# A change to a kernel

A Trainium2 kernel in Tile for eight cores. Each change is traced through the code before it is run; then its result is given, and at the end why.

## The inputs

From the reference program:

~~~python
kernel_name = 'mk_vit_tower_d1_tok_img768_r4_5b4ac8'
~~~

The reference program's inputs, by name, type and shape, before any split over the cores:

~~~text
x: bfloat16 [64, 3, 224, 224]
L0_tok_W_lin: bfloat16 [192, 768]
L0_tok_b_lin: bfloat16 [192]
L0_tok_cls_token: bfloat16 [1, 192]
L0_attn_Wq: bfloat16 [192, 192]
L0_attn_bq: bfloat16 [192]
L0_attn_Wk: bfloat16 [192, 192]
L0_attn_bk: bfloat16 [192]
L0_attn_Wv: bfloat16 [192, 192]
L0_attn_bv: bfloat16 [192]
L0_ffn_posembed: bfloat16 [16, 192]
L0_ffn_pos_w: bfloat16 [192, 192]
L0_ffn_pos_b: bfloat16 [192]
L0_ffn_gate_w: bfloat16 [192, 192]
L0_ffn_gate_b: bfloat16 [192]
L0_ffn_eg_w: bfloat16 [16, 96, 192]
L0_ffn_eu_w: bfloat16 [16, 96, 192]
L0_ffn_ed_w: bfloat16 [16, 192, 192]
L0_ffn_sg_w: bfloat16 [192, 384]
L0_ffn_su_w: bfloat16 [192, 384]
L0_ffn_sd_w: bfloat16 [384, 192]
L0_ffn_ln_g: bfloat16 [192]
L0_ffn_ln_b: bfloat16 [192]
L0_ffn_m1_w: bfloat16 [192, 192]
L0_ffn_m1_b: bfloat16 [192]
L0_ffn_m2_w: bfloat16 [192, 192]
L0_ffn_m2_b: bfloat16 [192]
~~~

## The kernel

This version passes the check below.

~~~python
import math
import concourse.bass as bass
import concourse.tile as tile
from concourse import mybir
from concourse.masks import make_identity
F32 = mybir.dt.float32
BF = mybir.dt.bfloat16
I32 = mybir.dt.int32
I16 = mybir.dt.int16
ALU = mybir.AluOpType
ACT = mybir.ActivationFunctionType
D = 192
C = 96
NIMG = 8
TOK = 197
T = NIMG * TOK
NT = T // 128
REM = T - NT * 128
E = 16
NLB = E * REM // 128
L0 = REM
PB = 11
HMAX = 13.9
HSTEP = HMAX / (1 << (PB - 1))
KMID = float(1 << 19)
KHALF = 519000.0
MAGIC = 12582912.0
GSHARE = 0.25
KBUFS = 3
XBUFS = 1
def input_shard_spec():
    return {"x": (("core_a", "core_b", "hbm"), None, None, None)}
def _stages(n, keep):
    st = []
    p = 1
    while p < n:
        k = p
        while k >= 1:
            prs = []
            for x in range(n):
                if k == p:
                    ok = (x // k) % 2 == 0
                else:
                    q = x % (2 * p)
                    ok = (q // k) % 2 == 1 and q + k < 2 * p
                if ok and x + k < n:
                    prs.append(x)
            moves = []
            prs = [x for x in prs if x // (2 * p) * 2 * p + p < n]
            if 2 * p > n:
                if k == p // 2:
                    moves = [x for x in prs if x >= keep]
                    prs = [x for x in prs if x < keep]
                elif k == p:
                    prs = [x for x in prs if x < n - p]
                else:
                    prs = [x for x in prs if x + k < n - (p - keep)]
            if prs:
                st.append((k, prs, moves))
            k //= 2
        p *= 2
    live = set(range(keep))
    res = []
    for k, prs, moves in reversed(st):
        both, mx, mn = [], [], []
        after = set(live)
        moves = [x for x in moves if x in live]
        live -= set(moves)
        mvsrc = {x + k for x in moves}
        for x in prs:
            a, b = x in live, (x + k) in live
            if a and b:
                both.append(x)
            elif a:
                mx.append(x)
            elif b:
                mn.append(x)
        for x in both + mx + mn:
            live.add(x)
            live.add(x + k)
        live |= mvsrc
        wrote = set(both) | set(mx) | {x + k for x in both + mn} | set(moves)
        res.append((k, both, mx, mn, sorted(after - wrote), moves))
    return res[::-1]
def _groups(xs):
    xs = sorted(xs)
    runs = []
    for x in xs:
        if runs and runs[-1][0] + runs[-1][1] == x:
            runs[-1][1] += 1
        else:
            runs.append([x, 1])
    def fold(items):
        out = []
        i = 0
        while i < len(items):
            x0, key = items[i]
            n, step = 1, 0
            j = i + 1
            while j < len(items) and items[j][1] == key:
                d = items[j][0] - items[j - 1][0]
                if n == 1:
                    step = d
                elif d != step:
                    break
                n += 1
                j += 1
            out.append((x0, (n, step if n > 1 else 0, key)))
            i = j
        return out
    l1 = fold([(x, r) for x, r in runs])
    l2 = fold(l1)
    res = []
    for x0, (no, so, (nm, sm, r)) in l2:
        res.append((x0, no, so, nm, sm, r))
    return res
STAGES = _stages(D, C)
def _split(both, share):
    n = len(both)
    want = int(n * share + 0.5)
    if want == 0:
        return n
    best = None
    for g in range(max(1, want * 3 // 4), min(n, want * 5 // 4 + 1) + 1):
        cost = len(_groups(both[:n - g])) * 69 + len(_groups(both[n - g:])) * 140 + abs(g - want) * 16
        if best is None or cost < best[0]:
            best = (cost, n - g)
    return best[1]
def _wires(t, g, b, shift=0):
    x0, no, so, nm, sm, r = g
    ap = [list(t.ap[0])]
    if no > 1:
        ap.append([so * b, no])
    if nm > 1:
        ap.append([sm * b, nm])
    ap.append([1, r * b])
    return bass.AP(t.tensor, t.offset + (x0 + shift) * b, ap)
def _plan(share):
    res = []
    for k, both, mx, mn, cp, mv in STAGES:
        nd = _split(both, share) if share > 0 else len(both)
        res.append((k, _groups(both + mx), _groups(both[:nd] + mn), _groups(both[nd:]), _groups(cp), _groups(mv)))
    return res
PLANS = {s: _plan(s) for s in (0.0, GSHARE)}
NST = len(STAGES)
def kernel(tc, ins, outs):
    nc = tc.nc
    out = outs[0]
    from contextlib import ExitStack
    with ExitStack() as es:
        cp = es.enter_context(tc.sbuf_pool(name="const", bufs=1))
        wk = es.enter_context(tc.sbuf_pool(name="work", bufs=2))
        pp = es.enter_context(tc.psum_pool(name="ps", bufs=1))
        def ps(tag, shape, dt=F32, bufs=1):
            return pp.tile(shape, dt, name=tag, tag=tag, bufs=bufs)
        pre_es = ExitStack()
        pre = pre_es.enter_context(tc.sbuf_pool(name="pre", bufs=1))
        ident = cp.tile([128, 128], BF, name="ident")
        make_identity(nc, ident[:])
        identf = cp.tile([128, 128], F32, name="identf")
        nc.vector.tensor_copy(out=identf[:], in_=ident[:])
        def load(name, shape, src, eng=None, dt=BF, pool=None):
            t = (pool or cp).tile(shape, dt, name=name)
            (eng or nc.sync).dma_start(out=t[:], in_=src)
            return t
        kc = "(c p) f -> p c f"
        wl_nat = load("wl_nat", [C, 2, 768], ins["L0_tok_W_lin"].rearrange(kc, p=C), pool=pre)
        wkn = load("wkn", [C, 2, D], ins["L0_attn_Wk"].rearrange(kc, p=C), nc.scalar, pool=pre)
        wvn = load("wvn", [C, 2, D], ins["L0_attn_Wv"].rearrange(kc, p=C), nc.scalar, pool=pre)
        wq1b = pre.tile([C, 2, D + 1], BF, name="wq1b")
        nc.scalar.dma_start(out=wq1b[:, :, 0:D], in_=ins["L0_attn_Wq"].rearrange(kc, p=C))
        with nc.allow_non_contiguous_dma(reason="bias column"):
            nc.scalar.dma_start(out=wq1b[:, :, D:D + 1], in_=ins["L0_attn_bq"].rearrange("(c p o) -> p c o", p=C, o=1))
        wq1 = cp.tile([C, 2, D + 1], F32, name="wq1")
        nc.gpsimd.tensor_copy(out=wq1[:], in_=wq1b[:])
        bc = cp.tile([33, D], BF, name="bc")
        nc.vector.memset(bc[:], 0.0)
        nc.sync.dma_start(out=bc[0:1, :], in_=ins["L0_tok_b_lin"].rearrange("(o f) -> o f", o=1))
        nc.sync.dma_start(out=bc[32:33, :], in_=ins["L0_tok_cls_token"][:, :])
        aux = cp.tile([33, 99], BF, name="aux")
        nc.vector.memset(aux[:], 0.0)
        nc.vector.memset(aux[0:1, 1:99], 1.0)
        nc.vector.memset(aux[32:33, 0:1], 1.0)
        wkvT = cp.tile([C + 1, 2, 2 * D], F32, name="wkvT")
        bkv = pre.tile([C + 1, 2 * D], BF, name="bkv")
        nc.sync.dma_start(out=bkv[C:C + 1, 0:D], in_=ins["L0_attn_bk"].rearrange("(o f) -> o f", o=1))
        nc.sync.dma_start(out=bkv[C:C + 1, D:2 * D], in_=ins["L0_attn_bv"].rearrange("(o f) -> o f", o=1))
        nc.vector.tensor_copy(out=wkvT[C:C + 1, 1, :], in_=bkv[C:C + 1, :])
        wT = cp.tile([C, 8, D], BF, name="wT")
        for c in range(2):
            p = ps("pa", [C, 8, C], BF, 3)
            v = wl_nat[:, c, :].rearrange("p (cs h s) -> p s h cs", h=2, s=8)
            wl_r = pre.tile([C, 8, 2, 48], BF, name="wl_r", bufs=2)
            for h in range(2):
                nc.vector.tensor_copy(out=wl_r[:, :, h, :], in_=v[:, :, h, :])
            for s in range(8):
                nc.tensor.transpose(p[:, s, :], wl_r[:, s, :, :].rearrange("p h c -> p (h c)"), ident[0:C, 0:C])
            nc.vector.tensor_copy(out=wT[:, :, c * C:(c + 1) * C], in_=p[:])
        for wi, wn in enumerate((wkn, wvn)):
            p = ps("pa", [C, 2, D], BF, 3)
            for dc in range(2):
                for ec in range(2):
                    nc.tensor.transpose(p[:, dc, ec * C:(ec + 1) * C], wn[:, ec, dc * C:(dc + 1) * C], ident[0:C, 0:C])
            nc.vector.tensor_copy(out=wkvT[0:C, :, wi * D:(wi + 1) * D], in_=p[:])
        posb = pre.tile([1, D], BF, name="posb")
        nc.scalar.dma_start(out=posb[:], in_=ins["L0_ffn_pos_b"].rearrange("(o f) -> o f", o=1))
        pemb = load("pemb", [E, D], ins["L0_ffn_posembed"][:, :], nc.scalar, pool=pre)
        posw = load("posw", [C, 2, D], ins["L0_ffn_pos_w"].rearrange(kc, p=C), nc.scalar, pool=pre)
        gatew = load("gatew", [C, 2, D], ins["L0_ffn_gate_w"].rearrange(kc, p=C), nc.scalar)
        ones1 = cp.tile([1, 128], BF, name="ones1")
        nc.vector.memset(ones1[:], 1.0)
        p = ps("pa", [C, 2, E], BF, 3)
        for c in range(2):
            nc.tensor.transpose(p[:, c, :], pemb[:, c * C:(c + 1) * C], ident[0:E, 0:E])
        pembT = pre.tile([C, 2, E], BF, name="pembT")
        nc.vector.tensor_copy(out=pembT[:], in_=p[:])
        pl = ps("pa", [E, D], F32, 3)
        for c in range(2):
            nc.tensor.matmul(pl[:], pembT[:, c, :], posw[:, c, :], start=(c == 0), stop=False)
        nc.tensor.matmul(pl[:], ones1[0:1, 0:E], posb[:], start=False, stop=True)
        pmx = pre.tile([E, 1], F32, name="pmx")
        nc.vector.reduce_max(pmx[:], pl[:], axis=mybir.AxisListType.X)
        nc.vector.tensor_scalar(out=pmx[:], in0=pmx[:], scalar1=-1.0, scalar2=None, op0=ALU.mult)
        pe = pre.tile([E, D], F32, name="pe")
        psm = pre.tile([E, 1], F32, name="psm")
        nc.scalar.activation(pe[:], pl[:], ACT.Exp, bias=pmx[:], accum_out=psm[:])
        nc.vector.reciprocal(psm[:], psm[:])
        nc.vector.tensor_scalar(out=pe[:], in0=pe[:], scalar1=psm[:], scalar2=None, op0=ALU.mult)
        pt = ps("pa", [C, 2, E], F32, 3)
        for c in range(2):
            nc.tensor.transpose(pt[:, c, :], pe[:, c * C:(c + 1) * C], identf[0:E, 0:E])
        peT = cp.tile([C, 2, E], F32, name="peT")
        nc.vector.tensor_copy(out=peT[:], in_=pt[:])
        gbr = pre.tile([1, D], BF, name="gbr")
        nc.scalar.dma_start(out=gbr[:], in_=ins["L0_ffn_gate_b"].rearrange("(o f) -> o f", o=1))
        gm = pre.tile([C, 1], F32, name="gm")
        nc.vector.tensor_reduce(gm[:], gatew[:].rearrange("p c f -> p (c f)"), axis=mybir.AxisListType.X, op=ALU.max, apply_absolute_value=True)
        gmT = ps("pa", [1, C], F32, 3)
        nc.tensor.transpose(gmT[:], gm[:], identf[0:C, 0:C])
        g1 = pre.tile([1, 2], F32, name="g1")
        nc.vector.tensor_reduce(g1[:, 0:1], gmT[:], axis=mybir.AxisListType.X, op=ALU.max)
        nc.vector.tensor_reduce(g1[:, 1:2], gbr[:], axis=mybir.AxisListType.X, op=ALU.max, apply_absolute_value=True)
        nc.vector.scalar_tensor_tensor(out=g1[:, 0:1], in0=g1[:, 0:1], scalar=HMAX, in1=g1[:, 1:2], op0=ALU.mult, op1=ALU.add)
        nc.vector.tensor_scalar(out=g1[:, 0:1], in0=g1[:, 0:1], scalar1=1.0 / KHALF, scalar2=1e-20, op0=ALU.mult, op1=ALU.max)
        onesf = pre.tile([1, 128], F32, name="onesf")
        nc.vector.memset(onesf[:], 1.0)
        gpb = ps("pa", [128, 1], F32, 3)
        nc.tensor.matmul(gpb[:], onesf[:], g1[:, 0:1], start=True, stop=True)
        isc = cp.tile([128, 1], F32, name="isc")
        nc.vector.tensor_scalar(out=isc[:], in0=gpb[:], scalar1=1.0 / (1 << PB), scalar2=None, op0=ALU.mult)
        ks = pre.tile([128, 1], F32, name="ks")
        nc.vector.reciprocal(ks[:], gpb[:])
        nc.vector.tensor_scalar(out=peT[:], in0=peT[:], scalar1=ks[0:C, :], scalar2=None, op0=ALU.mult)
        magic = cp.tile([1, 2 * D], BF, name="magic")
        nc.vector.memset(magic[:], MAGIC)
        brow = pre.tile([1, D], F32, name="brow")
        nc.vector.tensor_scalar(out=brow[:], in0=gbr[:], scalar1=ks[0:1, :], scalar2=KMID, op0=ALU.mult, op1=ALU.add)
        gw = cp.tile([C + 1, 2, E, D], F32, name="gw")
        for c in range(2):
            nc.vector.tensor_tensor(
                out=gw[0:C, c, :, :],
                in0=gatew[:, c, :].unsqueeze(1).broadcast_to([C, E, D]),
                in1=peT[:, c, :].unsqueeze(2).broadcast_to([C, E, D]),
                op=ALU.mult,
            )
        for e in range(E):
            nc.scalar.dma_start(out=gw[C:C + 1, 1, e, :], in_=brow[:])
        gf = cp.tile([C + 1, 2, D], F32, name="gf")
        nc.gpsimd.tensor_copy(out=gf[0:C, :, :], in_=gatew[:])
        nc.scalar.dma_start(out=gf[C:C + 1, 1, :], in_=brow[:])
        egw = load("egw", [C, E, D], ins["L0_ffn_eg_w"].rearrange("e p f -> p e f"))
        euw = load("euw", [C, E, D], ins["L0_ffn_eu_w"].rearrange("e p f -> p e f"))
        edw = cp.tile([C, 2, E, D], BF, name="edw")
        for c in range(2):
            nc.sync.dma_start(out=edw[:, c, :, :], in_=ins["L0_ffn_ed_w"][:, c * C:(c + 1) * C, :].rearrange("e p f -> p e f"))
        sgw = load("sgw", [C, 2, 2 * D], ins["L0_ffn_sg_w"].rearrange(kc, p=C))
        suw = load("suw", [C, 2, 2 * D], ins["L0_ffn_su_w"].rearrange(kc, p=C))
        sdw = load("sdw", [C, 4, D], ins["L0_ffn_sd_w"].rearrange(kc, p=C))
        m1w = load("m1w", [C, 2, D], ins["L0_ffn_m1_w"].rearrange(kc, p=C), pool=pre)
        m2w = cp.tile([C + 1, 2, D], BF, name="m2w")
        nc.sync.dma_start(out=m2w[0:C, :, :], in_=ins["L0_ffn_m2_w"].rearrange(kc, p=C))
        nc.sync.dma_start(out=m2w[C:C + 1, 1, :], in_=ins["L0_ffn_m2_b"].rearrange("(o f) -> o f", o=1))
        lng = cp.tile([C, 2], BF, name="lng")
        lnb = cp.tile([C, 2], BF, name="lnb")
        m1b = cp.tile([C, 2], BF, name="m1b")
        with nc.allow_non_contiguous_dma(reason="per-feature vectors"):
            nc.sync.dma_start(out=lng[:], in_=ins["L0_ffn_ln_g"].rearrange("(c p) -> p c", p=C))
            nc.sync.dma_start(out=lnb[:], in_=ins["L0_ffn_ln_b"].rearrange("(c p) -> p c", p=C))
            nc.sync.dma_start(out=m1b[:], in_=ins["L0_ffn_m1_b"].rearrange("(c p) -> p c", p=C))
        m1g = cp.tile([C, 2, D], BF, name="m1g")
        for c in range(2):
            nc.vector.tensor_scalar(out=m1g[:, c, :], in0=m1w[:, c, :], scalar1=lng[:, c:c + 1], scalar2=None, op0=ALU.mult)
        m1bias = cp.tile([C, 2], F32, name="m1bias")
        pb = ps("pa", [C, 2], F32, 3)
        for mc in range(2):
            for c in range(2):
                nc.tensor.matmul(pb[:, mc:mc + 1], m1w[:, c, mc * C:(mc + 1) * C], lnb[:, c:c + 1], start=(c == 0), stop=(c == 1))
        nc.vector.tensor_tensor(out=m1bias[:], in0=pb[:], in1=m1b[:], op=ALU.add)
        nhalf = cp.tile([128, 1], F32, name="nhalf")
        nc.vector.memset(nhalf[:], -0.5)
        def ln_stats(src, m, eps):
            st = wk.tile([128, 6], F32, name="st", bufs=4)
            mv = wk.tile([128, 2], F32, name="mv", bufs=4)
            rs = wk.tile([128, 1], F32, name="rs", bufs=4)
            nb = wk.tile([128, 1], F32, name="nb", bufs=4)
            nc.vector.bn_stats(st[0:m, :], src)
            nc.vector.bn_aggr(mv[0:m, :], st[0:m, :])
            nc.gpsimd.tensor_scalar(out=rs[0:m, :], in0=mv[0:m, 1:2], scalar1=eps, scalar2=None, op0=ALU.add)
            nc.gpsimd.tensor_tensor(out=rs[0:m, :], in0=rs[0:m, :], in1=nhalf[0:m, :], op=ALU.pow)
            nc.vector.scalar_tensor_tensor(out=nb[0:m, :], in0=mv[0:m, 0:1], scalar=-1.0, in1=rs[0:m, :], op0=ALU.mult, op1=ALU.mult)
            return rs, nb
        pre_es.close()
        sp = es.enter_context(tc.sbuf_pool(name="sort", bufs=1))
        x = ins["x"]
        isq = 1.0 / math.sqrt(D)
        hnTs, codes, h2s, hbs, K0s, KFs = {}, {}, {}, {}, {}, {}
        def rows_of(t):
            return REM if t < 0 else 128
        def pieces(g0, m):
            res = []
            a = g0
            while a < g0 + m:
                if a < L0:
                    t, c, e = -1, a, L0
                else:
                    t = (a - L0) // 128
                    c, e = (a - L0) % 128, L0 + (t + 1) * 128
                e = min(e, g0 + m)
                res.append((t, c, a - g0, e - a))
                a = e
            return res
        def slot(t):
            if t not in hnTs:
                nr = rows_of(t)
                sfx = "L" if t < 0 else ""
                nb = 1 if t < 0 else 4
                hnTs[t] = wk.tile([C + 1, 2, nr], F32, name="hnT" + sfx, bufs=nb)
                nc.gpsimd.memset(hnTs[t][C:C + 1, 1, :], 1.0)
                codes[t] = wk.tile([nr, D], I32, name="code" + sfx, bufs=nb)
                h2s[t] = wk.tile([nr, D], F32, name="h2t" + sfx, bufs=1 if t < 0 else 6)
        Xs = {}
        def loadx(n):
            X = wk.tile([C, 16 + 14 * 224], BF, name="X", bufs=XBUFS)
            Xs[n] = X
            nc.gpsimd.memset(X[:, 0:16], 0.0)
            for c in range(3):
                src = x[n, c, :, :].rearrange("(pi si) w -> si pi w", si=16)
                nc.sync.dma_start(out=X[c * 16:c * 16 + 16, 16:].rearrange("p (a w) -> p a w", w=224), in_=src)
                nc.sync.dma_start(
                    out=X[48 + c * 16:64 + c * 16, 16:].rearrange("p (a w) -> p a w", w=224)[:, :, 0:216],
                    in_=src[:, :, 8:224],
                )
        def image(n):
            if n not in Xs:
                loadx(n)
                yield
            X = Xs[n]
            xnT = wk.tile([C + 1, 2, TOK], F32, name="xnT", bufs=1)
            nc.gpsimd.memset(xnT[C:C + 1, 1, :], 1.0)
            hps = [ps("h", [99, D], F32, 2) for _ in range(2)]
            kvs = []
            for k in range(2):
                m = 99 - k
                t0 = 99 * k
                hp = hps[k]
                nc.tensor.matmul(hp[0:m, :], aux[:, k:99], bc[:], start=True, stop=False)
                for s in range(8):
                    o = s + 16 * t0
                    nc.tensor.matmul(hp[0:m, :], X[:, o:o + 16 * (m - 1) + 1:16], wT[:, s, :], start=False, stop=(s == 7))
            yield
            if n + 1 < NIMG and XBUFS > 1:
                loadx(n + 1)
            for k in range(2):
                m = 99 - k
                t0 = 99 * k
                hp = hps[k]
                rs, nb = ln_stats(hp[0:m, :], m, 1e-5)
                yield
                xn = wk.tile([99, D], F32, name="xn", bufs=2)
                nc.scalar.activation(xn[0:m, :], hp[0:m, :], ACT.Identity, bias=nb[0:m, :], scale=rs[0:m, :])
                yield
                tp = ps("pa", [C, 2, 100], F32, 3)
                for c in range(2):
                    nc.tensor.transpose(tp[:, c, 0:m], xn[0:m, c * C:(c + 1) * C], identf[0:m, 0:m])
                yield
                nc.scalar.copy(xnT[0:C, :, t0:t0 + m], tp[:, :, 0:m])
                yield
                kp = ps("pa", [99, 2 * D], F32, 3)
                nc.tensor.matmul(kp[0:m, :], xnT[0:C, 0, t0:t0 + m], wkvT[0:C, 0, :], start=True, stop=False)
                nc.tensor.matmul(kp[0:m, :], xnT[0:C + 1, 1, t0:t0 + m], wkvT[:, 1, :], start=False, stop=True)
                yield
                kv = wk.tile([99, 2 * D], F32, name="kv", bufs=2)
                nc.scalar.copy(kv[0:m, :], kp[0:m, :])
                kvs.append(kv)
            yield
            KV = ps("pa", [C, 2, D], F32, 3)
            for ec in range(2):
                for k in range(2):
                    m = 99 - k
                    nc.tensor.matmul(KV[:, ec, :], kvs[k][0:m, ec * C:(ec + 1) * C], kvs[k][0:m, D:2 * D], start=(k == 0), stop=(k == 1))
            yield
            KVs = wk.tile([C, 2, D], F32, name="KVs", bufs=1)
            nc.scalar.activation(KVs[:], KV[:], ACT.Copy, scale=isq)
            yield
            Mp = ps("pa", [C + 1, 2, D], F32, 3)
            for dc in range(2):
                for ec in range(2):
                    nc.tensor.matmul(Mp[0:C + dc, dc, :], wq1[:, ec, dc * C:dc * C + C + dc], KVs[:, ec, :], start=(ec == 0), stop=(ec == 1))
            yield
            M = wk.tile([C + 1, 2, D], F32, name="M", bufs=1)
            nc.scalar.copy(M[0:C, 0, :], Mp[0:C, 0, :])
            nc.scalar.copy(M[:, 1, :], Mp[:, 1, :])
            yield
            for k in range(2):
                m = 99 - k
                t0 = 99 * k
                hp = hps[k]
                nc.tensor.matmul(hp[0:m, :], xnT[0:C, 0, t0:t0 + m], M[0:C, 0, :], start=False, stop=False, skip_group_check=True)
                nc.tensor.matmul(hp[0:m, :], xnT[:, 1, t0:t0 + m], M[:, 1, :], start=False, stop=True, skip_group_check=True)
            yield
            for k in range(2):
                m = 99 - k
                t0 = 99 * k
                hp = hps[k]
                g0 = n * TOK + t0
                pcs = pieces(g0, m)
                for t, c, o, l in pcs:
                    slot(t)
                rs, nb = ln_stats(hp[0:m, :], m, 1e-5)
                yield
                hn = wk.tile([99, D], F32, name="hn", bufs=2)
                nc.scalar.activation(hn[0:m, :], hp[0:m, :], ACT.Identity, bias=nb[0:m, :], scale=rs[0:m, :])
                h2 = wk.tile([99, D], F32, name="h2", bufs=2)
                nc.scalar.copy(h2[0:m, :], hp[0:m, :])
                yield
                cd = wk.tile([99, D], I32, name="cd", bufs=2)
                nc.scalar.activation(cd[0:m, :], hn[0:m, :], ACT.Copy, scale=1.0 / HSTEP, bias=float(1 << (PB - 1)))
                tp = ps("pa", [C, 2, 100], F32, 3)
                for c in range(2):
                    nc.tensor.transpose(tp[:, c, 0:m], hn[0:m, c * C:(c + 1) * C], identf[0:m, 0:m])
                yield
                for t, c, o, l in pcs:
                    nc.scalar.copy(hnTs[t][0:C, :, c:c + l], tp[:, :, o:o + l])
                    nc.sync.dma_start(out=codes[t][c:c + l, :], in_=cd[o:o + l, :])
                    nc.sync.dma_start(out=h2s[t][c:c + l, :], in_=h2[o:o + l, :])
                yield
        def kgen(t):
            left = t < 0
            hnT = hnTs[t]
            nr = rows_of(t)
            hb = wk.tile([C, 2, 128], BF, name="hb", bufs=4)
            nc.gpsimd.tensor_copy(out=hb[:, :, 0:nr], in_=hnT[0:C, :, :])
            hbs[t] = hb
            yield
            if left:
                K = sp.tile([128, D, NLB], I32, name="KL", bufs=3)
                K0s[t] = K
                lt = sp.tile([128, D * E], F32, name="K", bufs=KBUFS)
                lT = lt[0:C + 1, 0:2 * E * REM].rearrange("p (c e r) -> p c e r", c=2, e=E)
                lrow = lt[:, 1280:1280 + NLB * D].bitcast(I32).rearrange("p (j d) -> p j d", j=NLB)
                for c in range(2):
                    nc.vector.tensor_tensor(
                        out=lT[0:C, c, :, :],
                        in0=hnT[0:C, c, :].unsqueeze(1).broadcast_to([C, E, REM]),
                        in1=peT[:, c, :].unsqueeze(2).broadcast_to([C, E, REM]),
                        op=ALU.mult,
                    )
                nc.gpsimd.memset(lT[C:C + 1, 1, :, :], 1.0)
                for i in range(E):
                    a = i * REM
                    while a < (i + 1) * REM:
                        b = min((i + 1) * REM, (a // 128 + 1) * 128)
                        nc.sync.dma_start(out=lrow[a % 128:a % 128 + b - a, a // 128, :], in_=codes[t][a - i * REM:b - i * REM, :])
                        a = b
                yield
                for j in range(NLB):
                    kp = ps("pa", [128, 2, D], F32, 3)
                    cc = slice(j * 128, j * 128 + 128)
                    l0 = lT[0:C, 0, :, :].rearrange("p e r -> p (e r)")[:, cc]
                    l1 = lT[:, 1, :, :].rearrange("p e r -> p (e r)")[:, cc]
                    nc.tensor.matmul(kp[:, 0, :], l0, gf[0:C, 0, :], start=True, stop=False)
                    nc.tensor.matmul(kp[:, 0, :], l1, gf[:, 1, :], start=False, stop=False)
                    nc.tensor.matmul(kp[:, 0, :], ones1[:], magic[:, 0:D], start=False, stop=True)
                    nc.vector.scalar_tensor_tensor(
                        out=K[:, :, j], in0=kp[:, 0, :].bitcast(I32), scalar=PB, in1=lrow[:, j, :],
                        op0=ALU.logical_shift_left, op1=ALU.bitwise_or)
                    yield
                return
            K = sp.tile([128, D, E], I32, name="K0", bufs=1)
            K0s[t] = K
            prev = None
            for i in range(0, E + 2, 2):
                if i < E:
                    kp = ps("pa", [128, 2, D], F32, 3)
                    nc.tensor.matmul(kp[:], hnT[0:C, 0, :], gw[0:C, 0, i:i + 2, :], start=True, stop=False)
                    nc.tensor.matmul(kp[:], hnT[:, 1, :], gw[:, 1, i:i + 2, :], start=False, stop=False)
                    nc.tensor.matmul(kp[:], ones1[:], magic[:], start=False, stop=True)
                if prev is not None:
                    j, pk = prev
                    cb = codes[t][:].unsqueeze(2).broadcast_to([128, D, 2])
                    pv = pk[:].rearrange("p b w -> p w b")
                    if t <= 0:
                        nc.vector.scalar_tensor_tensor(
                            out=K[:, :, j:j + 2], in0=pk[:].bitcast(I32).rearrange("p b w -> p w b"), scalar=PB, in1=cb,
                            op0=ALU.logical_shift_left, op1=ALU.bitwise_or)
                    else:
                        nc.scalar.activation(K[:, :, j:j + 2], pv, ACT.Copy, scale=float(1 << PB), bias=-MAGIC * (1 << PB))
                        nc.gpsimd.tensor_tensor(out=K[:, :, j:j + 2], in0=K[:, :, j:j + 2], in1=cb, op=ALU.add)
                prev = (i, kp)
                yield
        def sort(t, share):
            left = t < 0
            B = NLB if left else E
            src = K0s.pop(t)
            for si in range(NST):
                k, gmx, gmn, ggp, gcp, gmv = PLANS[share()][si]
                if si == NST - 1:
                    dst = sp.tile([128, C, B], I32, name="KFL" if left else "KF", bufs=1)
                elif left:
                    dst = sp.tile([128, D, B], I32, name="KL", bufs=3)
                else:
                    dst = sp.tile([128, D, B], I32, name="K", bufs=KBUFS)
                sf = src[:].bitcast(F32)
                df = dst[:].bitcast(F32)
                si_, di_ = src[:], dst[:]
                for g in ggp:
                    nc.gpsimd.tensor_tensor(out=_wires(di_, g, B, k), in0=_wires(si_, g, B), in1=_wires(si_, g, B, k), op=ALU.add)
                for g in gmx:
                    nc.vector.tensor_tensor(out=_wires(df, g, B), in0=_wires(sf, g, B), in1=_wires(sf, g, B, k), op=ALU.max)
                for g in gcp:
                    nc.scalar.copy(_wires(df, g, B), _wires(sf, g, B))
                for g in gmv:
                    nc.scalar.copy(_wires(df, g, B), _wires(sf, g, B, k))
                for g in gmn:
                    nc.vector.tensor_tensor(out=_wires(df, g, B, k), in0=_wires(sf, g, B), in1=_wires(sf, g, B, k), op=ALU.min)
                for g in ggp:
                    o = _wires(di_, g, B, k)
                    nc.gpsimd.tensor_tensor(out=o, in0=o, in1=_wires(di_, g, B), op=ALU.subtract)
                src = dst
                if si == NST - 1:
                    KFs[t] = dst
                yield
        def post(t):
            left = t < 0
            B = NLB if left else E
            nrow = rows_of(t)
            cols = slice(0, L0) if left else slice(L0 + t * 128, L0 + t * 128 + 128)
            KF = KFs.pop(t)
            hb = hbs.pop(t)
            nk = wk.tile([128, E], F32, name="nk")
            nc.gpsimd.tensor_scalar(out=nk[:, 0:B], in0=KF[:, 0, :], scalar1=isc[:], scalar2=-1.0, op0=ALU.mult, op1=ALU.mult)
            yield
            ex = wk.tile([128, C, E], BF, name="ex", bufs=1)
            hq = wk.tile([128, C, E], BF, name="hq", bufs=1)
            sm = wk.tile([128, E], F32, name="sm")
            rb = wk.tile([128, E], BF, name="rb")
            for b in range(B):
                nc.scalar.activation(ex[:, :, b], KF[:, :, b], ACT.Exp, bias=nk[:, b:b + 1], scale=isc[:], accum_out=sm[:, b:b + 1])
                if b % 4 == 3:
                    yield
            nc.vector.tensor_scalar(out=KF[:], in0=KF[:], scalar1=(1 << PB) - 1, scalar2=None, op0=ALU.bitwise_and)
            nc.vector.reciprocal(sm[:, 0:B], sm[:, 0:B])
            nc.vector.tensor_copy(out=rb[:, 0:B], in_=sm[:, 0:B])
            yield
            nc.scalar.activation(hq[:, :, 0:B], KF[:], ACT.Copy, scale=HSTEP, bias=-HSTEP * (1 << (PB - 1)))
            nc.vector.tensor_tensor(out=ex[:, :, 0:B], in0=ex[:, :, 0:B], in1=rb[:, 0:B].unsqueeze(1).broadcast_to([128, C, B]), op=ALU.mult)
            yield
            for i in range(4):
                w4 = slice(24 * i, 24 * i + 24)
                nc.gpsimd.tensor_tensor(out=ex[:, w4, 0:B], in0=ex[:, w4, 0:B], in1=hq[:, w4, 0:B], op=ALU.mult)
                yield
            uT = wk.tile([C, E * 128], BF, name="uT", bufs=1)
            for b0 in range(0, B, 8):
                w = min(8, B - b0)
                tp = ps("w", [C, 8, 128], BF, 2)
                for j in range(w):
                    nc.tensor.transpose(tp[:, j, :], ex[:, :, b0 + j], ident[:])
                yield
                nc.scalar.copy(uT[:, b0 * 128:(b0 + w) * 128], tp[:, 0:w, :].rearrange("p a b -> p (a b)"))
            y = ps("y", [128, D], F32, 1)
            sa = wk.tile([C, 4, 128], BF, name="sa", bufs=1)
            su = wk.tile([C, 4, 128], BF, name="su", bufs=1)
            for wi, ww in enumerate((sgw, suw)):
                sps = ps("w", [C, 4, 128], F32, 2)
                for mc in range(4):
                    for c in range(2):
                        nc.tensor.matmul(sps[:, mc, 0:nrow], ww[:, c, mc * C:(mc + 1) * C], hb[:, c, 0:nrow], start=(c == 0), stop=(c == 1))
                yield
                nc.scalar.activation((sa, su)[wi][:, :, 0:nrow], sps[:, :, 0:nrow], (ACT.Silu, ACT.Copy)[wi])
            nc.gpsimd.tensor_tensor(out=sa[:, :, 0:nrow], in0=sa[:, :, 0:nrow], in1=su[:, :, 0:nrow], op=ALU.mult)
            yield
            for mc in range(4):
                nc.tensor.matmul(y[0:nrow, :], sa[:, mc, 0:nrow], sdw[:, mc, :], start=(mc == 0), stop=False)
            gps, avs = {}, {}
            for e in range(E + 2):
                if e < E:
                    gp = ps("w", [C, 4, 128], F32, 2)
                    for wi, ww in enumerate((egw, euw)):
                        for mc in range(2):
                            nc.tensor.matmul(gp[:, 2 * wi + mc, 0:nrow], ww[:, e, mc * C:(mc + 1) * C], uT[:, e * nrow:(e + 1) * nrow], start=True, stop=True)
                    gps[e] = gp
                if 1 <= e <= E:
                    gp = gps.pop(e - 1)
                    sg = wk.tile([C, 2, 128], BF, name="sg", bufs=2)
                    uu = wk.tile([C, 2, 128], BF, name="uu", bufs=2)
                    nc.scalar.activation(sg[:, :, 0:nrow], gp[:, 0:2, 0:nrow], ACT.Silu)
                    nc.scalar.copy(uu[:, :, 0:nrow], gp[:, 2:4, 0:nrow])
                    av = wk.tile([C, 2, 128], BF, name="av", bufs=3)
                    nc.gpsimd.tensor_tensor(out=av[:, :, 0:nrow], in0=sg[:, :, 0:nrow], in1=uu[:, :, 0:nrow], op=ALU.mult)
                    avs[e - 1] = av
                if e >= 2:
                    av = avs.pop(e - 2)
                    for mc in range(2):
                        nc.tensor.matmul(y[0:nrow, :], av[:, mc, 0:nrow], edw[:, mc, e - 2, :], start=False, stop=(e - 2 == E - 1 and mc == 1))
                yield
            rs, nb = ln_stats(y[0:nrow, :], nrow, 1e-6)
            yield
            z = wk.tile([128, D], BF, name="z", bufs=1)
            nc.scalar.activation(z[0:nrow, :], y[0:nrow, :], ACT.Identity, bias=nb[0:nrow, :], scale=rs[0:nrow, :])
            yield
            tp = ps("w", [C, 2, 128], BF, 2)
            for c in range(2):
                nc.tensor.transpose(tp[:, c, 0:nrow], z[0:nrow, c * C:(c + 1) * C], ident[0:nrow, 0:nrow])
            yield
            zT = wk.tile([C, 2, 128], BF, name="zT", bufs=1)
            nc.scalar.copy(zT[:, :, 0:nrow], tp[:, :, 0:nrow])
            yield
            mp = ps("w", [C, 2, 128], F32, 2)
            sT = wk.tile([C + 1, 2, 128], BF, name="sT", bufs=1)
            nc.gpsimd.memset(sT[C:C + 1, 1, :], 1.0)
            for mc in range(2):
                for c in range(2):
                    nc.tensor.matmul(mp[:, mc, 0:nrow], m1g[:, c, mc * C:(mc + 1) * C], zT[:, c, 0:nrow], start=(c == 0), stop=(c == 1))
            yield
            for mc in range(2):
                nc.scalar.activation(sT[0:C, mc, 0:nrow], mp[:, mc, 0:nrow], ACT.Silu, bias=m1bias[:, mc:mc + 1])
            yield
            op = ps("w", [128, D], F32, 2)
            nc.tensor.matmul(op[0:nrow, :], sT[0:C, 0, 0:nrow], m2w[0:C, 0, :], start=True, stop=False)
            nc.tensor.matmul(op[0:nrow, :], sT[:, 1, 0:nrow], m2w[:, 1, :], start=False, stop=True)
            yield
            ob = wk.tile([128, D], BF, name="ob")
            nc.vector.tensor_tensor(out=ob[0:nrow, :], in0=op[0:nrow, :], in1=h2s[t][:], op=ALU.add)
            yield
            every = wk.tile([128, 8, D], BF, name="every", bufs=1)
            with tc.collective(replica_groups=[list(range(8))], shared_outs=[every[0:nrow]], sems=1) as cc:
                (recv,) = cc.sems
                cc.remote_dma_broadcast_einops(every[0:nrow], ob[0:nrow, :], remote_sem=recv, repeat="R p f -> S p R f")
                cc.wait_inc(recv, 16, acquire=[every[0:nrow]])
            of = out[:, :, :].rearrange("(r n) t f -> r (n t) f", r=8)
            nc.sync.dma_start(out=of[:, cols, :].rearrange("r p f -> p r f"), in_=every[0:nrow])
            yield
        done_img = [0]
        def prep(t):
            need = -(-(L0 + (t + 1) * 128) // TOK)
            while done_img[0] < need:
                n = done_img[0]
                done_img[0] += 1
                yield from image(n)
            yield from kgen(t)
        def drain(g):
            if g is not None:
                for _ in g:
                    pass
        def step(g, n):
            for _ in range(n):
                if g is None:
                    return None
                try:
                    next(g)
                except StopIteration:
                    return None
            return g
        active = {}
        posts = []
        share = lambda: GSHARE if len(active) > 1 else 0.0
        loadx(0)
        drain(prep(-1))
        active[-1] = sort(-1, lambda: 0.0)
        drain(prep(0))
        active[0] = sort(0, share)
        nxt = 1
        prg = prep(1)
        half = NST // 2
        sl = 0
        while active or posts:
            sl += 1
            if nxt < NT and (sl % half == 0):
                drain(prg)
                active[nxt] = sort(nxt, share)
                nxt += 1
                prg = prep(nxt) if nxt < NT else None
            for t in list(active):
                if step(active[t], 1) is None:
                    pass
                if t in KFs:
                    drain(active.pop(t))
                    posts.append(post(t))
            prg = step(prg, 2)
            if posts:
                n = 3 if len(posts) == 1 else 6
                if step(posts[0], n) is None:
                    posts.pop(0)
~~~

## The check

Each version is built for the chip and then run in the instruction-level simulator with its race detector on. The run must end, and the outputs must be finite and agree with the reference within bounds. A version can fail by a data race, a semaphore race, a deadlock, NaN or inf, wrong values, a read of memory that it has not written, or a refusal by the build. The simulator fills memory that was never written with NaN and refuses most reads of bytes that still belong to an earlier tile. Tile gives a tile its slot at its first write; tiles of one tag take their slots in the order in which the code first writes them, while other ready work may be reordered; a deadlock over slots is found when the kernel is built.

## Change 1, to the kernel above

~~~diff
--- before.py
+++ after.py
@@ -683,6 +683,8 @@
         prg = prep(1)
         half = NST // 2
         sl = 0
+        ET = mybir.EngineType
+        es.enter_context(tc.manual_schedule(engines={ET.PE, ET.Activation, ET.DVE, ET.Pool}))
         while active or posts:
             sl += 1
             if nxt < NT and (sl % half == 0):
~~~

### Trace

1. The diff has one hunk, placed just before `while active or posts:`. `ET` aliases the engine enum. `tc.manual_schedule(engines={PE, Activation, DVE, Pool})` is entered on `es`, so it covers the whole main loop. SP, which issues most DMAs, is left out. No buffer, bank, semaphore, tag, shape or index changes; what changes is whether these four engines' ready work may move ahead of stalled work.

2. The body of `manual_schedule` is not printed. Its name and engine list say that the named engines keep the code's order. Then a first write that waits for a slot stalls everything later on its engine. The test for each tag is therefore whether the old tile's last access is traced before the new tile's first write, or can at least run without the stalled engine.

3. Loop numbers. T = 1576, NT = 12, REM = L0 = 40, NLB = 5. For D = 192, p = 1..128 gives 1+2+...+8 = 36 stages, so NST = 36 and half = 18. Sorts -1 and 0 step at sl = 1..36. Sort 1 starts at sl 18 and sort 2 at sl 36.

4. Does tag `K` (3 slots) jam? With two sorts the writes go a1, b1, a2, b2. b2 needs a1's slot, and a1 was last read by a2's stage, already traced. At sl 36 sort 0 writes `KF`, reading its last K tile, before sort 2 writes its first. That closes.

5. Does `K0` (1 slot) jam? In each slot the sorts step before `prg = step(prg, 2)`, so sort t reads `K0` before kgen(t+1) writes it. Closed. `KF` (1 slot): KF(0) is written at sl 36. post(-1) takes 40 steps at six per slot and ends at sl 42. post(0) reaches its `hq` read, the last of KF, at sl 45, and KF(1) is written at sl 53. Closed.

6. PSUM tags. `w` (2) holds `gps[e]` and `gps[e-1]`; gp(e+1) comes after e-1's reads. `pa` (3) holds two `kp` in kgen. `y` (1) is read by `z` before the next post. `h` (2) serves one image at a time. All are traced in time.

7. Long-lived SBUF tags. `hnT` and `code` (4) end in kgen of their own tile, and images run at most two tiles ahead. `h2t` (6) ends at `ob`: tile u needs post(u-6), traced by then. Both close.

8. `hb` (4 slots) is written by `nc.gpsimd.tensor_copy(out=hb[:, :, 0:nr], ...)` in kgen and read only by the `sps` matmuls in post. The left tile uses the same tag. First writes go -1, 0, 1, 2, then 3, so hb(3) needs hb(-1)'s slot. When is hb(3) traced?

9. `need` for prep(2) is ceil(424/197) = 3; for prep(3) it is ceil(552/197) = 3. Prep(3) therefore runs no image and goes straight to kgen(3). At sl 36 `drain(prg)` finishes kgen(2), sort 2 starts and prg = prep(3). The sorts step, and post(-1) is appended. Then `prg = step(prg, 2)` traces the hb(3) copy on Pool. Only after that does `step(posts[0], n)` trace post(-1)'s first line.

10. Can hb(-1) be freed without Pool? Its readers are the `sgw`/`suw` matmuls of post(-1). On PE these follow the transposes of `ex`. `ex` comes from Exp with `bias=nk`, and `nk` is `nc.gpsimd.tensor_scalar`, later on Pool than the hb(3) copy. `ex` is also multiplied on Pool by `hq`. The cycle is: hb(3) copy, slot of hb(-1), `sps` matmuls, PE transposes, `ex`, Pool `nk`, queued behind the hb(3) copy.

11. Did the free order avoid this? There, Pool could take `nk` and the `ex` multiplies while the hb(3) copy waited for its slot. The Trainium skill's PSUM page calls the GpSimd queue strict FIFO, so once the emitted order is fixed, hardware offers no escape. Later tiles are safe: hb(4) is traced from sl 54, after post(0)'s `sps` near sl 47.

12. Weighing: the `hb` cycle depends on no timing, only on four slots and the fixed trace order at sl 36. No operand or value in the code changes, and Tile still adds the waits that the data needs, so races and wrong numbers have no likely source. The forecast is a deadlock over slots, found when the kernel is built.

Verdict before the run: it deadlocks (chance of passing: 5 in 100).

### Result

The version deadlocked.

~~~text
concourse.bass_interp.DeadlockException: Deadlock detected!
Tile hb_1537 (needed by I-1538, InstTensorCopy from kernel.py::452) is waiting for a slot of tag 'hb' (without tag= or offset=, a tile's tag is its name) of pool 'work' (bufs=4); all of that tag's slots are held by hb_1379, hb_443, hb_495, hb_850.
If the tiles on a line above must be live at the same time, raise bufs= for their tag or give some of them another tag.
Core 0, ins I-1545, InstTensorScalarPtr from kernel.py::551 deadlocked waiting for instruction I-1538, InstTensorCopy from kernel.py::452 to start in instruction I-1545
Core 0, ins I-1550, InstActivation from kernel.py::558 deadlocked waiting for instruction I-1545, InstTensorScalarPtr from kernel.py::551 to complete in instruction I-1550
Core 0, ins I-1551, InstActivation from kernel.py::558 deadlocked waiting for instruction I-1545, InstTensorScalarPtr from kernel.py::551 to complete in instruction I-1551
Core 0, ins I-1551, InstActivation from kernel.py::558 deadlocked waiting for instruction I-1550, InstActivation from kernel.py::558 to start in instruction I-1551
Core 0, ins I-1552, InstActivation from kernel.py::558 deadlocked waiting for instruction I-1551, InstActivation from kernel.py::558 to start in instruction I-1552
Core 0, ins I-1554, InstActivation from kernels/tile
~~~

## Trying a fix

Steps 8 to 10 found this: hb_1537 is tile 3's `hb`, needed by I-1538, while I-1545 is `nk` of post(-1), behind it. All four slots are held. The left tile needs its own tag, as its `hnT` has; a fifth full slot would cost more space.

~~~diff
--- before.py
+++ after.py
@@ -449,5 +449,5 @@
             hnT = hnTs[t]
             nr = rows_of(t)
-            hb = wk.tile([C, 2, 128], BF, name="hb", bufs=4)
+            hb = wk.tile([C, 2, nr], BF, name="hbL" if left else "hb", bufs=1 if left else 4)
             nc.gpsimd.tensor_copy(out=hb[:, :, 0:nr], in_=hnT[0:C, :, :])
             hbs[t] = hb
~~~

Tiles 0 to 3 then fill the four `hb` slots, and hb(4), traced from sl 54, follows the `sps` matmuls of post(0) near sl 47. Later tiles keep that distance. `hbL` costs 160 bytes per partition before padding, and its readers stop at column 40. A recount of `K`, `K0`, `KF`, `h2t` and the PSUM tags finds no second cycle. What remains is the unprinted collective under a fixed Pool order. Chance of passing: 86 in 100.

The patched version passed the check.

The run confirms that with `hbL` split off, four `hb` slots suffice for the check; the patched version was not run on a chip. The patch cures the fault: the slot cycle is gone, not hidden. It keeps `tc.manual_schedule` on all four engines and gives up only the space of `hbL`. By the code's counts, `bufs=5` on the shared tag would be another place to mend; that was not run.

## Why change 1 failed

The deciding rule is that an engine named in `tc.manual_schedule` keeps the code's order, so a first write that waits for a slot holds back everything behind it on that engine. It comes from the message, where one Pool instruction waits for another merely to start; the body of `manual_schedule` is not printed. Before the change, free ordering protected these lines: Pool could run `nk` while the copy waited.

On a chip. The build stops while the instructions are being ordered, so no program exists and nothing reaches a chip.

The trace in hindsight. Steps 9 and 10 decided it, and both hold: the copy for `hb(3)` is traced before `nk`, and `hb(-1)` cannot be freed without `nk`.

Step 2 rested on the unprinted body of `manual_schedule`; the wait between the two Pool instructions bears out its reading. The patched version passed with the other tags untouched, so the run showed no second fault behind the first.

To carry over. When a change fixes engine order to code order, count for each tag whose readers come much later whether the next first write is placed, on its engine, ahead of work that the oldest tile's release depends on.
